# A change to a kernel

A Trainium2 kernel in raw Bass. Each change is traced through the code before it is run; then its result is given, and at the end why.

## The inputs

From the reference program:

~~~python
kernel_name = 'mk_seq_preln_d2_jaxref_r8_5d52ce'
~~~

The reference program's inputs, by name, type and shape:

~~~text
L0_attn_x: float32 [2, 512, 512]
L0_attn_wq: float32 [512, 512]
L0_attn_bq: float32 [512]
L0_attn_wk: float32 [512, 128]
L0_attn_bk: float32 [128]
L0_attn_wv: float32 [512, 128]
L0_attn_bv: float32 [128]
L0_ffn_w1: float32 [1376, 512]
L0_ffn_w2: float32 [1376, 512]
L0_ffn_w3: float32 [512, 1376]
L1_attn_W_in: float32 [2048, 512]
L1_attn_conv_w: float32 [1024, 4]
L1_attn_conv_b: float32 [1024]
L1_attn_Wx: float32 [64, 1024]
L1_attn_dt_ln_w: float32 [32]
L1_attn_b_ln_w: float32 [16]
L1_attn_c_ln_w: float32 [16]
L1_attn_Wdt: float32 [1024, 32]
L1_attn_dt_bias: float32 [1024]
L1_attn_A: float32 [1024, 16]
L1_attn_D_param: float32 [1024]
L1_attn_W_out: float32 [512, 1024]
L1_ffn_base_w: float32 [512, 512]
L1_ffn_base_b: float32 [512]
L1_ffn_A: float32 [64, 512]
L1_ffn_B: float32 [16, 512, 64]
L1_ffn_router_w: float32 [16, 512]
~~~

## The kernel

This version passes the check below. Parts that the changes do not touch are left out, as marked.

~~~python
import itertools
import math
from contextlib import ExitStack
import numpy as np
import concourse.bass as bass
from concourse import mybir
F32 = mybir.dt.float32
BF16 = mybir.dt.bfloat16
U32 = mybir.dt.uint32
ALU = mybir.AluOpType
ACT = mybir.ActivationFunctionType
AXX = mybir.AxisListType.X
P = 128
NB, S, E = 2, 512, 512
NT = NB * S // P
TS_ = S // P
EC = E // P
BANK = 512
H, KV, HD = 32, 8, 16
REP = H // KV
GC = (REP + 1) * HD
QK = KV * GC
NG = NB * KV
PARTS = 6
KROWS = PARTS * HD
HF = 1376
NH = -(-HF // P)
BLK = 64
# ... lines 29 to 38 stand in the diff
    mixed = [x for pair in itertools.zip_longest(b, a[LEAD:]) for x in pair if x is not None]
    return a[:LEAD] + mixed
ORDER = interleave()
FIRST = {LATE[u]: t for t, (u, i) in enumerate(ORDER) if i == 0}
LAST = {LATE[u]: t for t, (u, i) in enumerate(ORDER) if i == EDGES_N - 1}
TURN = [sum(v % 2 == u % 2 for v, _ in ORDER[:t]) for t, (u, i) in enumerate(ORDER)]
W3_EARLY_AFTER = {0: (0, 1), 1: (2, 3)}
Y_RANGES = ((0, 4), (4, 6), (6, 8), (8, 10), (10, NH))
NR = len(Y_RANGES)
Y_BEHIND = {(W12, 5): [(0, 0), (0, 1)], (W12, 6): [(0, 2)], (W12, 7): [(0, 3), (0, 4)], (W12, 8): [(0, 5)],
            (W12, 9): [(0, 6)], (W12, 10): [(0, 7)]}
Y_BEHIND.update({(W3, k): [(k - 1, i) for i in range(NT)] for k in range(2, len(PAIRS))})
def plan():
# ... lines 52 to 58 stand in the diff
        turned = pe
        for rng, i in Y_BEHIND.get(unit, ()):
            pe += part * (Y_RANGES[rng][1] - Y_RANGES[rng][0])
            at_["out", rng, i] = after(pe) + 2
        if m == W12:
            pe = max(pe, turned + copies)
            for b in range(NB):
                pe += gate_up
                at_["gate", k, b] = after(pe) + 2
                at_["hidden", k, b] = after(pe) + 3
            if k in W3_EARLY_AFTER:
# ... lines 70 to 76 stand in the diff
NK = DC * NB
PER = NS // 2
NQ = NK * PER
BQ_ = DC * PER
POOL_P = (3, 7)
BY_POOL = [q for q in range(NQ) if q % PER in POOL_P]
RANK = [sum(p % PER not in POOL_P for p in range(q)) for q in range(NQ + 1)]
# ... lines 84 to 105 left out
STEPS = NF4[1:] - NF4[:-1]
# ... lines 107 to 122 left out
SIGNS = sign_args()
CONSTS = {}
def constants():
    at, parts = 0, []
# ... lines 127 to 146 left out
    put("edge_bias", np.tile(np.array([c for _, c in SIGNS], np.float32), (P, 1)))
# ... lines 148 to 152 left out
def build(nc, x, cst, wqkv, bqkv, w1, w2, w3, w_in, conv, wx, lnw, wdt, acol, w_out, base_w, base_b, lora_a, lora_b, out):
    ctx = ExitStack()
    with ctx:
        sem = lambda name: ctx.enter_context(nc.semaphore(name))
        arena = ctx.enter_context(nc.sbuf_tensor("arena", [P, 53200], F32))
        psum = ctx.enter_context(nc.psum_tensor("psum", [P, 8 * BANK], F32))
        def at(off, n, rows=P):
            return arena[0:rows, off:off + n]
        def at16(off, n, rows=P):
            return arena[0:rows, off:off + n // 2].bitcast(BF16)
        def bank(b, n=1, rows=P):
            return psum[0:rows, b * BANK:(b + n) * BANK]
        X = at(0, NT * E).rearrange("p (i e) -> p i e", e=E)
        XNT = at(4096, EC * NB * S).rearrange("p (c t) -> p c t", c=EC)
        NCST = CONST.shape[1]
        C = at(8192, NCST)
        const = lambda name, rows=P: C[0:rows, CONSTS[name][0]:CONSTS[name][0] + CONSTS[name][1]]
# ... lines 170 to 176 left out
        XN = at(small + 144, 2 * E).rearrange("p (k e) -> p k e", e=E)
        R0 = small + 144 + 1024
        ident = const("ident")
        o = R0
        WQ = at(o, EC * 768).rearrange("p (c n) -> p c n", c=EC); o += EC * 768
        BQ = at(o, 768); o += 768
        R = at(o, NT * QK).rearrange("p (i n) -> p i n", i=NT); o += NT * QK
        V1 = at(o, NT * KV * 32).rearrange("p (i k d) -> p i k d", i=NT, k=KV); o += NT * KV * 32
        QC = at(o, QK).rearrange("p (h d) -> p h d", d=HD); o += QK
        QS = at(o, QK).rearrange("p (h d) -> p h d", d=HD); o += QK
        SKW = TS_ * 5 * KROWS
        SK = at16(o, 2 * SKW).rearrange("p (k t s q d) -> p k t s q d", k=2, t=TS_, s=5, d=HD)
        SKF = at16(o, 2 * SKW).rearrange("p (k t s c) -> p k t s c", k=2, t=TS_, s=5); o += SKW
# ... lines 190 to 196 stand in the diff
        MSF = at16(o, 64).rearrange("p (k t c) -> p k t c", k=2, t=TS_); o += 32
        MTS = at16(o, 2 * S).rearrange("p (k t) -> p k t", k=2); o += S
        REC = at(o, 16).rearrange("p (t j) -> p t j", j=REP); o += 16
        TMP = at(o, TS_ * REP * HD).rearrange("p (t j d) -> p t j d", t=TS_, j=REP); o += TS_ * REP * HD
        assert o <= 39460, o
        o = R0
        HT = at(o, NH * NB * S).rearrange("p (h t) -> p h t", h=NH); o += NH * NB * S
        DQ3 = at(o, NH * E).rearrange("p (h e) -> p h e", h=NH); o += NH * E
        DQT = at(o, 2 * 2 * E).rearrange("p (k w c h) -> p k w c h", k=2, w=2, c=EC); o += 2 * 2 * E
        SG = at(o, NB * S); o += NB * S
        NMARK = 4
        MARK = at(o, NMARK * 2 * E).rearrange("p (k n) -> p k n", k=NMARK); o += NMARK * 2 * E
        NACC = at(o, 2 * 2 * E).rearrange("p (k n) -> p k n", k=2); o += 4 * E
        DQ = at(o, 2 * 2 * E).rearrange("p (k w e) -> p k w e", k=2, w=2); o += 4 * E
        assert o <= 39460, o
# ... lines 212 to 218 stand in the diff
        RING = 4
        WR = at(46504, RING * 2 * E).rearrange("p (k w e) -> p k w e", k=RING, w=2)
        o = 46504 + RING * 2 * E
        ETERM = at(o, 4 * BANK).rearrange("p (k n) -> p k n", k=2); o += 4 * BANK
        AM = at(o, RING * 4 * 16).rearrange("p (k q n) -> p k q n", k=RING, q=4); o += RING * 64
        assert o <= 53200, o
        U = at(R0, DC * NB * S).rearrange("p (b c t) -> p b c t", b=NB, c=DC)
        BR = at(R0 + 8192, NS * S).rearrange("p (n t) -> p n t", n=NS)
        CR = at(R0 + 16384, NS * S).rearrange("p (n t) -> p n t", n=NS)
        o = R0 + 24576
# ... lines 229 to 235 left out
        WO = at(42024, 4 * E).rearrange("p (c n) -> p c n", c=4)
# ... lines 237 to 240 left out
        AC = at(46376, P)
# ... lines 242 to 248 left out
        CP = at(51240, DC * 7).rearrange("p (c n) -> p c n", n=7)
# ... lines 250 to 276 left out
        init_done = sem("init_done")
        ln_var, ln_rstd, ln_xn, ln_tr, ln_ev = (sem(n) for n in ("ln_var", "ln_rstd", "ln_xn", "ln_tr", "ln_ev"))
        qkv_done, rope_read, rope_done, v_done = (sem(n) for n in ("qkv_done", "rope_read", "rope_done", "v_done"))
# ... lines 280 to 282 left out
        st_ps, exp_done, pv_done, os_ev, et_tr, et_used, x_attn = (
            sem(n) for n in ("st_ps", "exp_done", "pv_done", "os_ev", "et_tr", "et_used", "x_attn"))
        am_done, w3_v, e_term, e_add, w3_dq, w3_tr, w3_ev, mark_done = (
            sem(n) for n in ("am_done", "w3_v", "e_term", "e_add", "w3_dq", "w3_tr", "w3_ev", "mark_done"))
        edge_done = [sem("edge_done_a"), sem("edge_done_b")]
        nf_v, dq_done, dq_tr, dq_ev, gu_ps, silu_done, ht_done, y_ps, x_ffn = (
            sem(n) for n in ("nf_v", "dq_done", "dq_tr", "dq_ev", "gu_ps", "silu_done", "ht_done", "y_ps", "x_ffn"))
# ... lines 290 to 305 left out
        dve_step, act_step, pool_step = sem("dve_step"), sem("act_step"), sem("pool_step")
        ROWS_LD = 2 * REP * 16
        class Steps:
            def __init__(self, eng, s):
                self.eng, self.s, self.n = eng, s, 0
            def step(self, ins):
                self.n += 1
                ins.then_inc(self.s, 1)
                return self.n
            def wait(self, n=None):
                self.eng.wait_ge(self.s, self.n if n is None else n)
        block = ctx.enter_context(nc.Block())
# ... lines 318 to 324 stand in the diff
            if m == W12:
                return WR[0:ht_rows(k), k % RING]
            lo = PAIRS[k][0] * P
            return W3G[:, :, lo:lo + sum(ht_rows(p) for p in PAIRS[k])]
        def like(buf, unit):
            m, k = unit
            if m == W12:
                return buf[0:ht_rows(k)].rearrange("p (w e) -> p w e", w=2)
            n = sum(ht_rows(p) for p in PAIRS[k])
            return buf[:, 0:4 * n].rearrange("p (g h) -> p g h", g=4)
        def half_of(a, w):
            n = a.shape[1] // 2
            return a[:, n * w:n * w + n]
        STEP_SUM = float(np.float32(float(NF4[0]) + float(STEPS.astype(np.float64).sum()) / 2))
        @block.sync
        def _(sp):
            xv = x.rearrange("(i p) e -> p i e", p=P)
            sp.dma_start(X[:, 0:TS_, :], xv[:, 0:TS_, :]).then_inc(ld_x[0], 16)
            sp.dma_start(C, cst).then_inc(ld_const, 16)
            sp.dma_start(WQ, wqkv.rearrange("(c p) n -> p c n", p=P)).then_inc(ld_qkv, 16)
            sp.dma_start(BQ, bqkv.broadcast_to([P, 768])).then_inc(ld_qkv, 16)
            sp.dma_start(X[:, TS_:NT, :], xv[:, TS_:NT, :]).then_inc(ld_x[1], 16)
            def load_w12(h):
                n = ht_rows(h)
# ... lines 349 to 357 stand in the diff
                for m in range(2):
                    for j in range(REP):
                        sp.dma_start(QT[KROWS + m:KROWS + m + 1, g % 4, j, :],
                                     MTS[REP * m + j:REP * m + j + 1, g % 2, :]).then_inc(ld_rows, 16)
            for h in range(RING, NH):
                sp.wait_ge(dq_done, 2 * (h - RING + 1))
                load_w12(h)
            sp.wait_ge(dq_done, 2 * NH)
# ... lines 366 to 371 left out
            sp.wait_ge(w3_tr, NH)
            sp.dma_start(AC, acol).then_inc(ld_ac, 16)
            wo = w_out.rearrange("(c p) n -> p c n", p=P)
            def spread(buf, p, b, x, done):
                rows = ROWS[b, x, 2 * p:2 * p + 2, :].rearrange("n t -> (n t)").unsqueeze(0)
                sp.dma_start(buf[:, 2 * p:2 * p + 2, :].rearrange("p n t -> p (n t)"), rows.broadcast_to([P, 2 * S])).then_inc(done[p], 16)
# ... lines 378 to 382 left out
            def next_rows(p):
                q = BQ_ - PER + p
                if q in BY_POOL:
                    sp.wait_ge(dbp_done, BY_POOL.index(q) + 1)
# ... lines 387 to 425 left out
            sp.dma_start(BB, base_b.broadcast_to([P, E])).then_inc(ld_moe, 16)
# ... lines 427 to 432 left out
        def _(dve):
            own = Steps(dve, dve_step)
            def statistics(k, half):
# ... lines 436 to 445 left out
                for i in tiles:
                    own.wait(n - TS_ + 1 + i % TS_)
                    m = own.step(V.bn_aggr(MV[:, i, :], ST6[:, i, :]))
                own.wait(m)
                V.tensor_scalar(VARE[:, tiles[0]:tiles[0] + TS_], MV[:, tiles[0]:tiles[0] + TS_, 1], 1e-5, None,
                                ALU.add).then_inc(ln_var, 1)
            def normalise(k, tiles=range(NT)):
                for i in tiles:
# ... lines 454 to 457 left out
                    V.tensor_scalar(XN[:, i % 2, :], X[:, i, :], MV[:, i, 0:1], RSTD[:, i:i + 1],
                                    ALU.subtract, ALU.mult).then_inc(ln_xn, 1)
            V.memset(V1, 0.0).then_inc(init_done, 1)
            dve.wait_ge(init_done, 1)
            V.memset(V1[:, :, :, HD:HD + 1], 1.0).then_inc(init_done, 1)
            V.memset(QT[KROWS:KROWS + 2, :, REP, :], 1.0).then_inc(init_done, 1)
            statistics(0, 0)
            dve.wait_ge(ld_const, 16)
            V.tensor_copy(identb, ident).then_inc(init_done, 1)
# ... lines 467 to 469 left out
            def rope(i):
                base = (i % 2) * 2 * BANK
# ... lines 472 to 475 left out
                own.wait()
# ... lines 477 to 483 left out
                V.tensor_tensor(QS, ps, sin, ALU.mult).then_inc(rope_read, 1)
                dve.wait_ge(rope_read, i + 1)
                r = R[:, i, :].rearrange("p (h d) -> p h d", d=HD)
                V.tensor_tensor(r[:, :, 0:HD // 2], QC[:, :, 0:HD // 2], QS[:, :, HD // 2:HD], ALU.subtract)
                V.tensor_tensor(r[:, :, HD // 2:HD], QS[:, :, 0:HD // 2], QC[:, :, HD // 2:HD], ALU.add)\
                 .then_inc(rope_done, 1)
            def w3_prepare(part):
                blocks = W3F.rearrange("p (n k) -> p n k", k=BLK)
# ... lines 492 to 495 left out
                elif part == 2:
                    own.wait()
                    own.step(V.tensor_copy(AMX.rearrange("p g b -> p (g b)").rearrange("p (n k) -> p n k", k=2),
                                           AM3[:, 0, :].unsqueeze(2).broadcast_to([P, 86, 2])))
                    own.step(V.tensor_scalar(AM3[:, 1, :], AM3[:, 0, :], 0.0, None, ALU.is_equal))
                    own.wait()
                    own.step(V.tensor_tensor(AM3[:, 2, :], AM3[:, 0, :], AM3[:, 1, :], ALU.add))
                    own.wait()
                    own.step(V.reciprocal(AM3[:, 3, :], AM3[:, 2, :]))
                else:
                    half = slice(43 * (part - 3), 43 * (part - 3) + 43)
                    own.wait()
                    V.tensor_tensor(blocks[:, half], blocks[:, half],
                                    AM3[:, 3, half].unsqueeze(2).broadcast_to([P, 43, BLK]), ALU.mult).then_inc(w3_v, 1)
            def prepare(h):
                n = ht_rows(h)
                am = AM[0:n, h % RING]
                raw = WR[0:n, h % RING].rearrange("p w e -> p (w e)").rearrange("p (b k) -> p b k", k=BLK)
                dve.wait_ge(ld_w12[h % RING], 32 * (h // RING + 1))
                if h >= RING:
                    dve.wait_ge(dq_done, 2 * (h - RING + 1))
                own.step(V.tensor_reduce(am[:, 0, :], raw, AXX, ALU.max, apply_absolute_value=True))
                own.wait()
                own.step(V.tensor_scalar(am[:, 1, :], am[:, 0, :], 0.0, None, ALU.is_equal))
                own.wait()
# ... lines 521 to 526 stand in the diff
                    v = WR[:, 0, w, :].rearrange("p (b k) -> p b k", k=BLK)
                    V.tensor_tensor(v, v, AM[:, 0, 3, w * (E // BLK):(w + 1) * (E // BLK)].unsqueeze(2)
                                    .broadcast_to([P, E // BLK, BLK]), ALU.mult).then_inc(nf_v, 1)
            for i in range(NT):
                rope(i)
                if i < 2:
                    normalise(0, (TS_ + 2 + i,))
                if i == 1:
                    prepare(0)
# ... lines 536 to 538 left out
            def row_max(g, t, j):
                if t == 0 and j == 0 and g >= 2:
                    dve.wait_ge(ms_ready, g - 1)
                n = (g * TS_ + t) * REP + j
# ... lines 543 to 551 left out
            def finish(g):
                b, kv = g // KV, g % KV
# ... lines 554 to 556 left out
                    dve.wait_ge(et_used, g)
                    dve.wait_ge(x_attn, g)
                own.step(V.reciprocal(REC, o_ps[:, :, :, HD]))
                own.wait()
                V.tensor_tensor(TMP, o_ps[:, :, :, 0:HD],
                                REC.unsqueeze(3).broadcast_to([P, TS_, REP, HD]), ALU.mult).then_inc(et_used, 1)
# ... lines 563 to 568 stand in the diff
                        if 0 <= n + 2 < NG:
                            row_max(n + 2, t, j)
                        if j == 0 and t and 0 <= n + 3 < NG:
                            evac_stack(n + 3, t - 1)
                        if j == 0 and t == 0 and 0 <= n - 2:
                            finish(n - 2)
# ... lines 575 to 590 stand in the diff
                mark, acc = like(MARK[:, t % NMARK], unit), like(NACC[:, u % 2], unit)
                dve.wait_ge(mark_done, t + 1)
                step = float(STEPS[i]) / 2
                if i == 0:
                    if u >= 2 and LATE[u - 2][0] == W12:
                        dve.wait_ge(dq_done, 2 * (LATE[u - 2][1] + 1))
                    elif u >= 2:
                        dve.wait_ge(w3_dq, sum(len(PAIRS[p]) for p in range(LATE[u - 2][1] + 1)))
                    V.tensor_scalar(acc, mark, step, STEP_SUM, ALU.mult, ALU.add).then_inc(done, 2)
                elif ORDER[t - 1][0] != u:
                    dve.wait_ge(done, 2 * k)
                    V.scalar_tensor_tensor(acc, mark, step, acc, ALU.mult, ALU.add).then_inc(done, 2)
                else:
                    for w in range(2):
                        part = half_of(acc, w)
                        dve.wait_ge(done, 2 * k - 1 + w)
                        V.scalar_tensor_tensor(part, half_of(mark, w), step, part, ALU.mult, ALU.add).then_inc(done, 1)
            def scale_codes(h, acc):
                n, am = ht_rows(h), AM[0:ht_rows(h), h % RING]
                for w in range(2):
                    if h >= 2:
                        dve.wait_ge(dq_tr, 2 * (h - 2) + w + 1)
                    dst = DQ[0:n, h % 2, w].rearrange("p (b k) -> p b k", k=BLK)
                    src = acc[:, w].rearrange("p (b k) -> p b k", k=BLK)
                    scale = am[:, 0, w * (E // BLK):(w + 1) * (E // BLK)].unsqueeze(2).broadcast_to([n, E // BLK, BLK])
                    V.tensor_tensor(dst, src, scale, ALU.mult).then_inc(dq_done, 1)
            def w3_finish_early(h):
                n = ht_rows(h)
                per = P // (BLK // 2)
                nb = n // (BLK // 2)
                w = W3G[:, :, h * P:h * P + n].rearrange("p g (b k) -> p g b k", k=BLK // 2)
                V.tensor_tensor(w, w, AMX[:, :, per * h:per * h + nb].unsqueeze(3).broadcast_to([P, 4, nb, BLK // 2]),
                                ALU.mult).then_inc(w3_dq, 1)
            def w3_finish(k, acc):
                per, at_ = P // (BLK // 2), 0
                for p in PAIRS[k]:
                    n = ht_rows(p)
                    nb = n // (BLK // 2)
                    src = acc[:, :, at_:at_ + n].rearrange("p g (b k) -> p g b k", k=BLK // 2)
                    dst = W3G[:, :, p * P:p * P + n].rearrange("p g (b k) -> p g b k", k=BLK // 2)
                    scale = AMX[:, :, per * p:per * p + nb].unsqueeze(3).broadcast_to([P, 4, nb, BLK // 2])
                    V.tensor_tensor(dst, src, scale, ALU.mult).then_inc(w3_dq, 1)
                    at_ += n
            def hidden(h, b):
                n, t = ht_rows(h), slice(b * S, b * S + S)
                dve.wait_ge(silu_done, 2 * h + b + 1)
                V.tensor_tensor(HT[0:n, h, t], SG[0:n, t], bank(4 + b)[0:n], ALU.mult).then_inc(ht_done, 1)
            def out_tile(rng, i):
                n = NT * rng + i
                dve.wait_ge(y_ps, n + 1)
# ... lines 641 to 650 stand in the diff
                w3_finish_early(p)
            def finish_unit(unit):
                u = LATE.index(unit)
                dve.wait_ge(edge_done[u % 2], 2 * (TURN[LAST[unit]] + 1))
                if unit[0] == W12:
                    scale_codes(unit[1], like(NACC[:, u % 2], unit))
                else:
                    w3_finish(unit[1], like(NACC[:, u % 2], unit))
            for t in range(LATE_STEPS + 1):
                if t < LATE_STEPS:
                    edge(t)
# ... lines 662 to 668 stand in the diff
                        prepare(h)
                for h, b in itertools.product(range(NH), range(NB)):
                    if t + 1 == AT["hidden", h, b]:
                        hidden(h, b)
                for rng, j in itertools.product(range(NR), range(NT)):
                    if t + 1 == AT["out", rng, j]:
                        out_tile(rng, j)
            for rng in range(1, NR):
                for i in range(NT):
                    if AT["out", rng, i] > LATE_STEPS + 1:
# ... lines 679 to 684 left out
            def convolve(j):
                b, c = divmod(j, DC)
# ... lines 687 to 690 left out
                own.step(V.tensor_scalar(cv, ps, CP[:, c, KC - 1:KC], CP[:, c, KC:KC + 1], ALU.mult, ALU.add))
                for lag in range(1, KC):
                    own.wait()
                    ins = V.scalar_tensor_tensor(cv[:, lag:S], ps[:, 0:S - lag], CP[:, c, KC - 1 - lag:KC - lag],
                                                 cv[:, lag:S], ALU.mult, ALU.add)
# ... lines 696 to 699 left out
            def scaled_rows(b):
                dve.wait_ge(rr_done, b + 1)
                dve.wait_ge(ss_ev, b + 1)
                V.scalar_tensor_tensor(PN[b], SS, LW[:, 0:1], RMS, ALU.mult, ALU.mult).then_inc(pn_done, 1)
# ... lines 704 to 707 left out
            def clear(b):
                V.memset(psum[:, b * BANK:b * BANK + 1], 0.0).then_inc(zero_done, 1)
            def times_b(q):
# ... lines 711 to 717 left out
                if r >= 2:
                    dve.wait_ge(scan_done, RANK.index(r - 1))
                V.tensor_tensor(DB[:, r % 2], bank(0).unsqueeze(1).broadcast_to([P, 2, S]), BR[:, 2 * p:2 * p + 2, :], ALU.mult)\
                 .then_inc(dbu_done, 1)
            def scan(q):
                if q % PER in POOL_P:
                    dve.wait_ge(dbp_done, BY_POOL.index(q) + 1)
# ... lines 725 to 731 left out
                V.tensor_tensor_scan(HF_[:, q % HN, :], bank(2 + 2 * (q % 2), 2), db.rearrange("p n t -> p (n t)"), 0.0,
                                     ALU.mult, ALU.add).then_inc(scan_done, 1)
            def gate(k):
# ... lines 735 to 737 left out
                V.tensor_tensor(U[:, b, c, :], bank(YS), GT, ALU.mult).then_inc(y_done, 1)
# ... lines 739 to 775 left out
            V.tensor_tensor(X, X, BB.unsqueeze(1).broadcast_to([P, NT, E]), ALU.add).then_inc(bias_done, 1)
# ... lines 777 to 781 left out
            own.wait()
# ... lines 783 to 785 left out
            own.wait()
            own.step(V.reciprocal(r8(2), r8(1)))
            own.wait()
            own.step(V.tensor_tensor(OH1, PB, rb(r8(2), NE), ALU.mult))
            own.wait()
            for i in range(NT):
                own.step(V.max(V8[:, i, :], OH1[:, i, :]))
            for i in range(NT):
                own.wait()
                own.step(V.max_index(I8[:, i, :], V8[:, i, :], OH1[:, i, :]))
            own.wait()
            own.step(V.tensor_copy(IF, I8[:, :, 0:2]))
            own.step(V.tensor_tensor(r8(3), V8[:, :, 0], V8[:, :, 1], ALU.add))
            own.wait()
            own.step(V.tensor_scalar(r8(0), r8(3), 1e-6, None, ALU.add))
            own.wait()
            own.step(V.reciprocal(r8(1), r8(0)))
            own.wait()
            own.step(V.tensor_scalar(r8(2), r8(1), 0.5, None, ALU.mult))
            own.wait()
            own.step(V.tensor_tensor(ROUTE_W, V8[:, :, 0:2], rb(r8(2), 2), ALU.mult))
            iota = const("iota").unsqueeze(1).broadcast_to([P, NT, NE])
            for k, oh in enumerate((OH1, OH2)):
                own.wait()
                own.step(V.tensor_tensor(oh, iota, rb(IF[:, :, k], NE), ALU.is_equal))
                own.wait()
                own.step(V.tensor_tensor(oh, oh, rb(ROUTE_W[:, :, k], NE), ALU.mult))
            own.wait()
            own.step(V.tensor_tensor(PB, OH1, OH2, ALU.add))
            own.wait()
            def low_rank(i):
                if i >= 2:
                    dve.wait_ge(z_tr, i - 1)
                V.tensor_tensor(Z[:, i % 2], PB[:, i, :].unsqueeze(2).broadcast_to([P, NE, RR]),
                                LG[:, i, 0:RR].unsqueeze(1).broadcast_to([P, NE, RR]), ALU.mult).then_inc(z_done, 1)
# ... lines 821 to 828 left out
        def _(pool):
            own = Steps(pool, pool_step)
            def rstd(k):
                for half in range(2):
                    pool.wait_ge(ln_var, 2 * k + half + 1)
                    G_.tensor_tensor(RSTD[:, TS_ * half:TS_ * half + TS_], VARE[:, TS_ * half:TS_ * half + TS_],
                                     const("mhalf"), ALU.pow).then_inc(ln_rstd, 1)
            pool.wait_ge(ld_const, 16)
            rstd(0)
            def sums(lo, hi):
                for s in range(lo, hi):
                    u, i = divmod(s, EDGES_N)
                    if i:
                        k = adds_after(s)
                        pool.wait_ge(e_term, s + 1)
                        if k > 1:
                            pool.wait_ge(e_add, k - 1)
                        acc = like(EACC[u % 2], EARLY[u])
                        dst = codes(EARLY[u]) if i == EDGES_N - 1 else acc
                        G_.tensor_tensor(dst, acc, like(ETERM[:, s % 2], EARLY[u]), ALU.add).then_inc(e_add, 1)
            def stack(g, part):
                b, kv = g // KV, g % KV
                r = R[:, TS_ * b:TS_ * b + TS_, GC * kv:GC * kv + GC].rearrange("p t (s d) -> p t s d", d=HD)
                sk = SK[:, g % 2]
                q, k = sk[:, :, 0:REP], sk[:, :, REP]
                if part == 0:
# ... lines 855 to 860 left out
                    own.wait()
                    own.step(G_.tensor_tensor(RES, r, sk[:, :, :, 0, :], ALU.subtract))
                elif part == 1:
                    own.wait()
                    own.step(G_.tensor_copy(sk[:, :, :, 4, :], RES))
                    own.wait()
                    own.step(G_.tensor_tensor(LO, RES, sk[:, :, :, 4, :], ALU.subtract))
                elif part == 2:
                    for dst, src in ((1, 0), (2, 0), (3, 4)):
                        own.step(G_.tensor_copy(q[:, :, :, dst, :], q[:, :, :, src, :]))
                else:
                    for dst, src in ((1, 4), (3, 0), (5, 0)):
                        own.step(G_.tensor_copy(k[:, :, dst, :], k[:, :, src, :]))
                    own.wait()
                    own.step(G_.tensor_copy(q[:, :, :, 5, :], LO[:, :, 0:REP]))
                    own.wait()
                    G_.tensor_copy(k[:, :, 2, :], LO[:, :, REP]).then_inc(sk_ready, 1)
            def split_max(g):
                pool.wait_ge(max_read, TS_ * REP * (g + 1))
                if g >= 2:
                    pool.wait_ge(mt_tr, g - 1)
                own.step(G_.tensor_copy(MS[:, g % 2, :, 0, :], MX[:, g % 2]))
# ... lines 883 to 890 stand in the diff
                        stack(n + 4, t)
                    sums(early(SLOT(n, t)), early(SLOT(n, t) + 1))
                if 0 <= n + 2 < NG:
                    split_max(n + 2)
            s0 = early(SLOT(NG, TS_))
            rstd(1)
            sums(s0, EARLY_STEPS)
            rstd(2)
            def times_u(k):
                b, c = divmod(k, DC)
# ... lines 901 to 904 left out
                G_.tensor_tensor(DU[:, k % 2, :], D[k % 2], U[:, b, c, :], ALU.mult).then_inc(du_done, 1)
            def pool_times_b(q):
                k, p, i = q // PER, q % PER, BY_POOL.index(q)
# ... lines 908 to 914 left out
                G_.tensor_tensor(DBP, DU[:, k % 2, :].unsqueeze(1).broadcast_to([P, 2, S]), BR[:, 2 * p:2 * p + 2, :], ALU.mult)\
                  .then_inc(dbp_done, 1)
            def times_c(q):
# ... lines 918 to 925 left out
                G_.tensor_tensor(G[q % GN], HF_[:, q % HN, :], CR[:, 2 * p:2 * p + 2, :].rearrange("p n t -> p (n t)"), ALU.mult)\
# ... lines 927 to 936 left out
            rstd(3)
        @block.scalar
        def _(act):
            own = Steps(act, act_step)
            def evac_ln(k, tiles=range(NT)):
                for i in tiles:
# ... lines 943 to 948 stand in the diff
                if i < TS_ - 1:
                    evac_ln(0, (TS_ + 1 + i,))
                act.wait_ge(rope_read, i + 1)
# ... lines 952 to 957 stand in the diff
                n = 2 * step + q
                act.wait_ge(st_ps, n + 1)
# ... lines 960 to 996 stand in the diff
                if i == 0 and unit[0] == W12:
                    act.wait_ge(nf_v, unit[1] + 2)
                if t >= NMARK:
                    act.wait_ge(edge_done[ORDER[t - NMARK][0] % 2], 2 * (TURN[t - NMARK] + 1))
                src = codes(unit)
                A.activation(like(MARK[:, t % NMARK], unit), src, ACT.Sign, scale=float(SIGNS[i][0]),
                             bias=const("edge_bias", src.shape[0])[:, i:i + 1]).then_inc(mark_done, 1)
            for n in range(-3, NG + 1):
                for t in range(TS_):
                    if 0 <= n < NG:
                        exps(TS_ * n + t, 0)
                    signs(early(SLOT(n, t)), early(SLOT(n, t) + 1))
                    if t == 1 and 0 <= n + 1 < NG:
# ... lines 1010 to 1012 left out
                        A.activation(MTS[0:2 * REP, (n + 1) % 2, :], bank(7)[0:2 * REP].bitcast(BF16)[:, 0:S], ACT.Copy)\
                         .then_inc(mt_ev, 1)
                    if 0 <= n < NG:
                        exps(TS_ * n + t, 1)
                    if t == 0:
                        if n >= 1:
                            act.wait_ge(pv_done, TS_ * n)
                            if n >= 3:
                                act.wait_ge(et_tr, n - 2)
                            A.activation(OS[:, (n - 1) % 2, :], bank(6), ACT.Copy).then_inc(os_ev, 1)
            signs(early(SLOT(NG, TS_)), EARLY_STEPS)
            for t in range(2):
                mark(t)
            evac_ln(1)
            def evac_w12(h):
                n = ht_rows(h)
                for w in range(2):
# ... lines 1030 to 1032 left out
                    A.activation(DQT[:, h % 2, w, :, 0:n], bank(w).rearrange("p (c h) -> p c h", c=EC)[:, :, 0:n], ACT.Copy)\
                     .then_inc(dq_ev, 1)
            def silu(h, b):
                n = ht_rows(h)
                act.wait_ge(gu_ps, 2 * h + b + 1)
                if h:
                    act.wait_ge(ht_done, 2 * (h - 1) + b + 1)
                A.activation(SG[0:n, b * S:b * S + S], bank(2 + b)[0:n], ACT.Silu).then_inc(silu_done, 1)
            def evac_w3(p):
                m = ht_rows(p)
                act.wait_ge(w3_tr, p + 1)
                A.activation(DQ3[0:m, p, :].rearrange("p (j q r) -> p j r q", j=2, r=2),
                             bank(p % 2)[0:m].rearrange("p (j r q) -> p j r q", j=2, r=2), ACT.Copy).then_inc(w3_ev, 1)
# ... lines 1046 to 1052 stand in the diff
                        for p in PAIRS[k]:
                            evac_w3(p)
                for h in range(NH):
                    if t == AT.get(("copy_early", h)):
                        for p in W3_EARLY_AFTER[h]:
                            evac_w3(p)
                    for b in range(NB):
                        if t == AT["gate", h, b]:
                            silu(h, b)
            evac_ln(2)
            def silu_u(j):
                b, c = divmod(j, DC)
                act.wait_ge(conv_done, j + 1)
                A.activation(U[:, b, c, :], CV[:, j % 2, :], ACT.Silu).then_inc(u_done, 1)
            def squares(b):
                act.wait_ge(ssm_ps, b + 1)
                if b:
                    act.wait_ge(pn_done, b)
                A.activation(SQ, bank((5, YS)[b])[0:SP_], ACT.Square).then_inc(sq_done, 1)
                A.activation(SS, bank((5, YS)[b])[0:SP_], ACT.Copy).then_inc(ss_ev, 1)
            def root(b):
                act.wait_ge(ms_ps, b + 1)
                own.step(A.activation(RMS, bank((DT, MISC)[b])[0:SP_], ACT.Ln, bias=const("eps", SP_)))
                own.wait()
                A.activation(RMS, RMS, ACT.Exp, scale=-0.5).then_inc(rr_done, 1)
            def silu_gate(k):
# ... lines 1079 to 1083 left out
                A.activation(GT, bank(DT), ACT.Silu).then_inc(gs_done, 1)
                A.preload_act_table_set("natural_log_exp_and_others")
            def diagonal(k):
                if k:
                    act.wait_ge(ysum, PER * (k - 1) + 1)
                A.activation(DIAG, ident, ACT.Copy, scale=CP[:, k % DC, 6:7]).then_inc(diag_done, 1)
            def softplus(k, part):
                bias = CP[:, k % DC, 5:6]
                if part == 0:
# ... lines 1093 to 1095 left out
                    A.activation(D[k % 2], bank(DT), ACT.Relu, bias=bias).then_inc(mx_done, 1)
                    act.wait_ge(mx_done, k + 1)
                    A.activation(bank(DT), bank(DT), ACT.Abs, bias=bias).then_inc(abs_done, 1)
# ... lines 1099 to 1101 left out
                else:
                    own.wait()
                    A.activation(bank(DT), bank(DT), ACT.Ln, bias=const("one")).then_inc(sp_done, 1)
            def decay(q, h):
                k, n = q // PER, 2 * (q % PER) + h
                at_ = (2 + 2 * (q % 2) + h) * BANK
# ... lines 1108 to 1111 left out
                A.activation(psum[:, at_ + h:at_ + S], D[k % 2][:, h:S], ACT.Exp,
                             scale=AC[:, NS * (k % DC) + n:NS * (k % DC) + n + 1]).then_inc(da_done, 1)
# ... lines 1114 to 1151 left out
            for i in range(NT):
                act.wait_ge(lg_ps, i + 1)
                A.activation(LG[:, i, :], bank(4 + i % 2)[:, 0:LC], ACT.Copy).then_inc(lg_ev, 1)
            act.wait_ge(lg_sub, 1)
            A.activation(PB, PB, ACT.Exp).then_inc(lg_exp, 1)
# ... lines 1157 to 1163 left out
        def _(pe):
# ... lines 1165 to 1175 left out
            for i in range(NT):
                pe.wait_ge(ln_ev, i + 1)
                if i >= 2:
                    pe.wait_ge(rope_read, i - 1)
                    pe.wait_ge(v_done, i - 1)
# ... lines 1181 to 1192 left out
            def turn_stack(g, r):
# ... lines 1194 to 1196 left out
                dst = bank(7)[0:KROWS].bitcast(BF16)
# ... lines 1198 to 1216 left out
            def score_cols(g, t, q):
                pe.wait_ge(ld_rows, ROWS_LD * (g + 1))
                n = 2 * (g * TS_ + t) + q
                if n >= 2:
                    pe.wait_ge(exp_done, n - 1)
# ... lines 1222 to 1224 left out
                mm.then_inc(st_ps, 1)
            def values(step):
                g, t = step // TS_, step % TS_
                pe.wait_ge(exp_done, 2 * step + 2)
# ... lines 1229 to 1233 left out
                mm.then_inc(pv_done, 1)
# ... lines 1235 to 1241 left out
            pe.wait_ge(init_done, 4)
            pe.wait_ge(rope_read, NT)
            pe.wait_ge(v_done, NT)
# ... lines 1245 to 1260 left out
            pe.wait_ge(os_ev, NG)
            transpose_ln(1)
            def turn_w12(h):
                n = ht_rows(h)
                for w in range(2):
                    pe.wait_ge(dq_done, 2 * h + w + 1)
                    if h and w == 0:
                        pe.wait_ge(dq_ev, 2 * h)
                        pe.wait_ge(w3_ev, W3_BEFORE[h])
# ... lines 1270 to 1272 left out
            def turn_w3(p):
                n = ht_rows(p)
# ... lines 1275 to 1282 left out
            def out_part(rng, i):
                k, (lo, hi) = NT * rng + i, Y_RANGES[rng]
                pe.wait_ge(ht_done, 2 * hi)
                pe.wait_ge(w3_ev, hi)
# ... lines 1287 to 1290 left out
                for h in range(lo, hi):
                    n = ht_rows(h)
                    mm = T.matmul(bank(6 + k % 2), HT[0:n, h, i * P:i * P + P], DQ3[0:n, h, :],
                                  start=(h == lo), stop=(h == hi - 1))
                mm.then_inc(y_ps, 1)
            def gate_up(h):
                n = ht_rows(h)
                pe.wait_ge(dq_ev, 2 * (h + 1))
                if h == 0:
                    pe.wait_ge(ln_ev, 2 * NT)
                for b in range(NB):
                    if h:
                        pe.wait_ge(ht_done, 2 * (h - 1) + b + 1)
                    for w in range(2):
                        for c in range(EC):
# ... lines 1306 to 1312 stand in the diff
                    for p in PAIRS[k]:
                        turn_w3(p)
                for rng, i in Y_BEHIND.get((m, k), ()):
                    out_part(rng, i)
                if m == W12:
                    gate_up(k)
                    for p in W3_EARLY_AFTER.get(k, ()):
# ... lines 1320 to 1325 left out
            def to_u(j, part):
                b, c = divmod(j, DC)
# ... lines 1328 to 1334 left out
            def to_ssm(j):
                b, c = divmod(j, DC)
# ... lines 1337 to 1340 left out
            def mean_square(b):
                pe.wait_ge(sq_done, b + 1)
                pe.wait_ge(ss_ev, b + 1)
                T.matmul(bank((DT, MISC)[b])[0:SP_], const("mean", SP_), SQ, start=True, stop=True).then_inc(ms_ps, 1)
# ... lines 1345 to 1449 left out
            def base(i):
# ... lines 1451 to 1507 left out
~~~

## The check

Each version is built for the chip and then run in the instruction-level simulator with its race detector on. The run must end, and the outputs must be finite and agree with the reference within bounds. A version can fail by a data race, a semaphore race, a deadlock, NaN or inf, wrong values, a read of memory that it has not written, or a refusal by the build. The simulator fills memory that was never written with NaN and refuses most reads of bytes that still belong to an earlier tile.

## Change 1, to the kernel above

~~~diff
--- before.py
+++ after.py
@@ -29,10 +29,12 @@
 EDGES_N = 15
 W12, W3 = range(2)
 PAIRS = [tuple(range(p, min(p + 2, NH))) for p in range(0, NH, 2)]
-EARLY = [(W12, 0), (W3, 0), (W3, 1)]
-LATE = [(W12, h) for h in range(1, NH)] + [(W3, k) for k in range(2, len(PAIRS))]
+EARLY = [(W12, 0), (W12, 1), (W3, 0), (W3, 1)]
+FIRST_W12 = [(W12, 0), (W12, 1)]
+LATE = [(W12, h) for h in range(2, NH)] + [(W3, k) for k in range(2, len(PAIRS))]
 EARLY_STEPS = EDGES_N * len(EARLY)
 LATE_STEPS = EDGES_N * len(LATE)
+EARLY_QKV = 12
 LEAD = 8
 def interleave():
     a, b = ([(u, i) for u in range(k, len(LATE), 2) for i in range(EDGES_N)] for k in range(2))
@@ -52,7 +54,7 @@
     step, turn, copies, gate_up, part = 1.55, 2.8, 3.5, 7.8, 0.97
     at_, pe = {}, 0.0
     after = lambda us: math.ceil(us / step)
-    for unit in [(W12, 0)] + LATE:
+    for unit in FIRST_W12 + LATE:
         m, k = unit
         pe = max(pe, (LAST.get(unit, -2) + 2) * step) + turn
         at_["copy", unit] = after(pe) + 2
@@ -70,7 +72,8 @@
                 at_["copy_early", k] = after(pe) + 3
     return at_
 AT = plan()
-W3_BEFORE = {h: sum(len(PAIRS[k]) for m, k in LATE[:LATE.index((W12, h))] if m == W3) + 2 * min(h, 2) for h in range(1, NH)}
+W3_BEFORE = {h: sum(len(PAIRS[k]) for m, k in LATE[:LATE.index((W12, h))] if m == W3) + 4 for h in range(2, NH)}
+W3_BEFORE[1] = 2
 DI, NS, RK, KC = 1024, 16, 32, 4
 DC = DI // P
 SP_ = 80
@@ -190,7 +193,8 @@
         RES = at(o, TS_ * GC).rearrange("p (t s d) -> p t s d", t=TS_, d=HD); o += TS_ * GC
         LO = at16(o, TS_ * GC).rearrange("p (t s d) -> p t s d", t=TS_, d=HD); o += TS_ * GC // 2
         QT = at16(o, 4 * 5 * S).rearrange("p (k s t) -> p k s t", k=4, s=5); o += 4 * 5 * S // 2
-        PR = at(o, 3 * REP * S).rearrange("p (k j t) -> p k j t", k=3, j=REP); o += 3 * REP * S
+        PR = at(o, 3 * REP * S).rearrange("p (k j t) -> p k j t", k=3, j=REP)
+        EMARK_QKV = at(o, 4 * BANK).rearrange("p (k n) -> p k n", k=2); o += 3 * REP * S
         OS = at(o, 2 * S).rearrange("p (k t) -> p k t", k=2); o += 2 * S
         MX = at(o, 32).rearrange("p (k t j) -> p k t j", k=2, t=TS_); o += 32
         MS = at16(o, 64).rearrange("p (k t m j) -> p k t m j", k=2, t=TS_, m=2)
@@ -212,7 +216,7 @@
         AM3 = at(39460, 4 * 86).rearrange("p (q n) -> p q n", q=4)
         AMX = at(39804, 172).rearrange("p (g b) -> p g b", g=4)
         EACC = [at(39976, 2 * BANK), at(R0 + 11008, 2 * BANK)]
-        EMARK = at(R0, 4 * BANK).rearrange("p (k n) -> p k n", k=2)
+        EMARK = [at(R0, 4 * BANK).rearrange("p (k n) -> p k n", k=2), EMARK_QKV]
         W3F = at(41000, 4 * HF)
         W3R = at(41000, 4 * HF).rearrange("p (j r h) -> p j r h", j=2, r=2)
         W3G = at(41000, 4 * HF).rearrange("p (g h) -> p g h", g=4)
@@ -318,7 +322,7 @@
         V, A, G_, T = nc.vector, nc.scalar, nc.gpsimd, nc.tensor
         ht_rows = lambda h: min(P, HF - h * P)
         SLOT = lambda n, t: TS_ * (n + 3) + t
-        early = lambda slot: min(max(0, slot) * EARLY_STEPS // SLOT(NG - 1, 0), EARLY_STEPS)
+        early = lambda slot: min(EARLY_QKV + max(0, slot) * (EARLY_STEPS - EARLY_QKV) // SLOT(NG - 1, 0), EARLY_STEPS)
         adds_after = lambda s: (EDGES_N - 1) * (s // EDGES_N) + s % EDGES_N
         def codes(unit):
             m, k = unit
@@ -349,9 +353,10 @@
                 sp.dma_start(WR[0:n, h % RING, 0, :], w1[h * P:h * P + n, :]).then_inc(ld_w12[h % RING], 16)
                 sp.dma_start(WR[0:n, h % RING, 1, :], w2[h * P:h * P + n, :]).then_inc(ld_w12[h % RING], 16)
             load_w12(0)
+            load_w12(1)
             sp.dma_start(W3F.rearrange("p (j n) -> p j n", j=2),
                          w3.rearrange("(j p r) h -> p j (r h)", p=P, r=2)).then_inc(ld_w3, 16)
-            for h in range(1, RING):
+            for h in range(2, RING):
                 load_w12(h)
             for g in range(NG):
                 sp.wait_ge(mt_ev, g + 1)
@@ -521,6 +526,12 @@
                 own.step(V.tensor_tensor(am[:, 2, :], am[:, 0, :], am[:, 1, :], ALU.add))
                 own.wait()
                 V.reciprocal(am[:, 3, :], am[:, 2, :]).then_inc(am_done, 1)
+            def scaled(h):
+                n = ht_rows(h)
+                b3 = WR[0:n, h % RING].rearrange("p w (b k) -> p (w b) k", k=BLK)
+                dve.wait_ge(am_done, h + 1)
+                V.tensor_tensor(b3, b3, AM[0:n, h % RING, 3].unsqueeze(2).broadcast_to([n, 2 * E // BLK, BLK]), ALU.mult)\
+                 .then_inc(nf_v, 1)
             def first_tile():
                 dve.wait_ge(am_done, 1)
                 for w in range(2):
@@ -563,6 +574,8 @@
                 dve.wait_ge(et_used, g + 1)
                 xs = X[:, TS_ * b:TS_ * b + TS_, REP * HD * kv:REP * HD * kv + REP * HD]
                 V.tensor_tensor(xs, xs, TMP.rearrange("p t j d -> p t (j d)"), ALU.add).then_inc(x_attn, 1)
+            prepare(1)
+            scaled(1)
             for n in range(-3, NG + 2):
                 for t in range(TS_):
                     for j in range(REP):
@@ -575,16 +588,10 @@
                     if n == NG - 1:
                         if t == 0:
                             statistics(1, 0)
-                        else:
+                        elif t > 1:
                             prepare(t)
             dve.wait_ge(et_tr, NG)
             dve.wait_ge(pv_done, NG * TS_)
-            def scaled(h):
-                n = ht_rows(h)
-                b3 = WR[0:n, h % RING].rearrange("p w (b k) -> p (w b) k", k=BLK)
-                dve.wait_ge(am_done, h + 1)
-                V.tensor_tensor(b3, b3, AM[0:n, h % RING, 3].unsqueeze(2).broadcast_to([n, 2 * E // BLK, BLK]), ALU.mult)\
-                 .then_inc(nf_v, 1)
             def edge(t):
                 u, i = ORDER[t]
                 unit, k, done = LATE[u], TURN[t], edge_done[u % 2]
@@ -641,10 +648,11 @@
                 if rng:
                     dve.wait_ge(x_ffn, n - NT + 1)
                 V.tensor_tensor(X[:, i, :], X[:, i, :], bank(6 + n % 2), ALU.add).then_inc(x_ffn, 1)
-            scaled(1)
+            scaled(2)
             statistics(1, 1)
-            dve.wait_ge(e_add, EDGES_N - 1)
-            scale_codes(0, codes((W12, 0)))
+            for m, h in FIRST_W12:
+                dve.wait_ge(e_add, (EDGES_N - 1) * (h + 1))
+                scale_codes(h, codes((m, h)))
             normalise(1)
             dve.wait_ge(e_add, (EDGES_N - 1) * len(EARLY))
             for p in range(4):
@@ -662,7 +670,7 @@
                 for unit in LATE:
                     if t == LAST[unit] + 1:
                         finish_unit(unit)
-                for h in range(2, NH):
+                for h in range(3, NH):
                     if t == max(0, FIRST[W12, h] - 8):
                         scaled(h)
                     if h >= 4 and t == FIRST[W12, h] - 12:
@@ -883,8 +891,10 @@
                 own.wait()
                 G_.tensor_tensor(MS[:, g % 2, :, 1, :], MX[:, g % 2], MS[:, g % 2, :, 0, :], ALU.subtract)\
                   .then_inc(ms_ready, 1)
+            sums(0, EARLY_QKV // 2)
             for part in range(4):
                 stack(0, part)
+            sums(EARLY_QKV // 2, EARLY_QKV)
             for n in range(-3, NG + 1):
                 for t in range(TS_):
                     if n + 4 < NG:
@@ -943,6 +953,40 @@
                     act.wait_ge(ln_tr, NT * k + i + 1)
                     A.activation(XNT[:, :, i * P:i * P + P], bank(6 + i % 2).rearrange("p (c t) -> p c t", c=EC), ACT.Copy)\
                      .then_inc(ln_ev, 1)
+            made = {}
+            emark = lambda s: EMARK[s < EDGES_N][:, s % 2]
+            def sign(s):
+                u, i = divmod(s, EDGES_N)
+                unit = EARLY[u]
+                if i == 0 and unit[0] == W12:
+                    act.wait_ge(nf_v, unit[1] + 2)
+                if i == 0 and unit[0] == W3:
+                    act.wait_ge(w3_v, 2)
+                if s >= 2:
+                    act.wait_ge(e_term, s - 1)
+                src = codes(unit)
+                made[s] = own.step(A.activation(like(emark(s), unit), src, ACT.Sign, scale=float(SIGNS[i][0]),
+                                                bias=const("edge_bias", src.shape[0])[:, i:i + 1]))
+            def signs(lo, hi):
+                for s in range(lo, hi):
+                    u, i = divmod(s, EDGES_N)
+                    if s == 0:
+                        sign(0)
+                    if s + 1 < EARLY_STEPS and s + 1 != EDGES_N:
+                        sign(s + 1)
+                    if s == EDGES_N:
+                        sign(s)
+                    own.wait(made[s])
+                    if i == 0:
+                        dst = EACC[u % 2]
+                        if u >= 2:
+                            act.wait_ge(e_add, (EDGES_N - 1) * (u - 1))
+                    else:
+                        dst = ETERM[:, s % 2]
+                        if s >= 3:
+                            act.wait_ge(e_add, adds_after(s - 2))
+                    A.activation(like(dst, EARLY[u]), like(emark(s), EARLY[u]), ACT.Copy,
+                                 scale=float(STEPS[i]) / 2, bias=0.0 if i else STEP_SUM).then_inc(e_term, 1)
             evac_ln(0, range(TS_ + 1))
             act.wait_ge(init_done, 4)
             for i in range(NT):
@@ -952,6 +996,8 @@
                 base = (i % 2) * 2 * BANK + QK
                 A.activation(V1[:, i, :, 0:HD], psum[:, base:base + KV * HD].rearrange("p (k d) -> p k d", d=HD), ACT.Copy)\
                  .then_inc(v_done, 1)
+                if i >= 2:
+                    signs(EARLY_QKV * (i - 2) // (NT - 2), EARLY_QKV * (i - 1) // (NT - 2))
             def exps(step, q):
                 if q == 0 and step >= 3:
                     act.wait_ge(pv_done, step - 2)
@@ -960,37 +1006,6 @@
                 A.activation(PR[:, step % 3, 2 * q:2 * q + 2, :],
                              bank(2 + 2 * q, 2).rearrange("p (j t) -> p j t", j=2), ACT.Exp, scale=HD ** -0.5)\
                  .then_inc(exp_done, 1)
-            made = {}
-            def sign(s):
-                u, i = divmod(s, EDGES_N)
-                unit = EARLY[u]
-                if s == 0:
-                    act.wait_ge(nf_v, 2)
-                if i == 0 and unit[0] == W3:
-                    act.wait_ge(w3_v, 2)
-                if s >= 2:
-                    act.wait_ge(e_term, s - 1)
-                src = codes(unit)
-                made[s] = own.step(A.activation(like(EMARK[:, s % 2], unit), src, ACT.Sign, scale=float(SIGNS[i][0]),
-                                                bias=const("edge_bias", src.shape[0])[:, i:i + 1]))
-            def signs(lo, hi):
-                for s in range(lo, hi):
-                    u, i = divmod(s, EDGES_N)
-                    if s == 0:
-                        sign(0)
-                    if s + 1 < EARLY_STEPS:
-                        sign(s + 1)
-                    own.wait(made[s])
-                    if i == 0:
-                        dst = EACC[u % 2]
-                        if u >= 2:
-                            act.wait_ge(e_add, (EDGES_N - 1) * (u - 1))
-                    else:
-                        dst = ETERM[:, s % 2]
-                        if s >= 3:
-                            act.wait_ge(e_add, adds_after(s - 2))
-                    A.activation(like(dst, EARLY[u]), like(EMARK[:, s % 2], EARLY[u]), ACT.Copy,
-                                 scale=float(STEPS[i]) / 2, bias=0.0 if i else STEP_SUM).then_inc(e_term, 1)
             def mark(t):
                 u, i = ORDER[t]
                 unit = LATE[u]
@@ -1046,7 +1061,7 @@
             for t in range(2, max(AT.values()) + 1):
                 if t < LATE_STEPS:
                     mark(t)
-                for m, k in [(W12, 0)] + LATE:
+                for m, k in FIRST_W12 + LATE:
                     if t == AT["copy", (m, k)] and m == W12:
                         evac_w12(k)
                     if t == AT["copy", (m, k)] and m == W3:
@@ -1306,7 +1321,7 @@
                             mm = T.matmul(bank(2 + 2 * w + b)[0:n], DQT[:, h % 2, w, c, 0:n], XNT[:, c, b * S:b * S + S],
                                           start=(c == 0), stop=(c == EC - 1))
                     mm.then_inc(gu_ps, 1)
-            for m, k in [(W12, 0)] + LATE:
+            for m, k in FIRST_W12 + LATE:
                 if m == W12:
                     turn_w12(k)
                 else:
~~~

### Trace

1. Hunks in order.
 - EARLY gains (W12,1); LATE begins at h=2; FIRST_W12 and EARLY_QKV=12 are new.
 - plan(), the scalar copy loop and the tensor loop iterate FIRST_W12+LATE; W3_BEFORE is re-based.
 - EMARK_QKV aliases the first 2048 words of PR (3·4·512 = 6144 words); EMARK becomes a list of two.
 - `early` starts at 12.
 - sync loads W12 tile 1 before W3F.
 - vector: `scaled` moves up, `prepare(1)` and `scaled(1)` precede the attention loop, `prepare(t)` runs for t>1, `scaled(2)` follows the loop, `scale_codes` runs for h=0,1, the late loop runs from h=3.
 - gpsimd: sums(0,6), stack(0,*), sums(6,12).
 - scalar: sign/signs move up, with calls inside the rope loop for i≥2.

2. Parities of LATE. NH = ceil(1376/128) = 11 and PAIRS has 6 entries. Old LATE: 10+4 = 14 units; new: 9+4 = 13. interleave splits even and odd positions, 7 and 6 units, and zip_longest filters None. TURN counts same-parity steps, so it follows. `edge` with u≥2 waits by LATE[u-2]: for u=2, LATE[0]=(W12,2), dq_done ≥ 6. That is met once tiles 0, 1 and 2 are scaled, two increments each. For W3 at u≥2, w3_dq sums PAIRS[0..k], counting early pairs from w3_finish_early, p in range(4). Consistent.

3. Does dq_done rise in tile order? scale_codes(0), (1), then late (2), (3)... in finish order. `h >= 2: dq_tr >= 2*(h-2)+w+1`: h=0 and 1 use DQ slots 0 and 1, no wait. Tile 1 is scaled by AM slot 1, whose `am[:,0]` prepare(1) wrote. DQ lies in the phase-two region at R0 past HT (11264), DQ3 (5632), DQT (2048), SG (1024), MARK (4096), NACC (2048): offset 26112 on. DQ slot 1 is at R0+27136..28160.

4. What lies there in phase one? WQ 3072, BQ 768 → 3840; QK = 8·5·16 = 640; R 5120 → 8960; V1 8·8·32 = 2048 → 11008; QC, QS 1280 → 12288; SKW = 4·5·96 = 1920, SK 1920 → 14208; RES 4·80 = 320, LO 160 → 14688; QT 5120 → 19808; PR 6144 → 25952; OS 1024 → 26976; MX 32, MS and so on follow. DQ slot 1 therefore covers MSF/MTS/REC/TMP. Vector waits et_tr ≥ NG and pv_done ≥ NG·TS_ before, and previously DQ slot 0 covered OS/MX as well. MTS (about 27072..27584) is read by sync row DMAs; the exps needed ld_rows for the last group, and pv_done ≥ all follows them. REC and TMP are vector's own, ended by finish with et_used and x_attn. Closed.

5. EACC: u=0 → 39976; u=1 → R0+11008, which is QC/QS/part... 11008..12032 = QC (11008..11648) and QS (11648..12288). Rope on vector uses QC and QS for every i up to 7. Formerly u=1 began deep in the attention loop. When does u=1 start now? s = 15. EARLY_QKV = 12 bounds the rope phase to s ≤ 11, with sign(12) ahead in EMARK_QKV. s=15 falls in the main loop: SLOT(12,... ) NG=16, SLOT(15,0) = 4·18 = 72, EARLY_STEPS = 60; early(slot) = 12 + slot·48//72. Step 15 is issued at slot with early(slot+1) ≥ 16: slot+1 = 6, slot 5. Old u=1 at slot 24ish of 45·slot/72. What orders the write of EACC[1] by scalar after vector's last QS/QC read? Scalar's loop `rope_read` i+1 = 8 covers only up to the multiplies; R writes read QC/QS afterwards, then rope_done. s=15 writes EACC[1] after sign(15), which waits `nf_v ≥ 3`: nf_v third increment is scaled(1), after rope on vector, issued after rope's last subtract/add. Vector completes in order (strict FIFO), scaled(1) waits am_done from prepare(1), whose own.wait chain follows rope. The detector may want a semaphore covering; same-engine in-order completion carries it, as nf_v increments from a later vector instruction. Also any NF for the unit's first read.

6. nf_v count: first_tile incs twice (w=0,1), so 2; scaled(1) → 3; scaled(2) → 4; scalar's `unit[1]+2`: h=1 → 3, h=2 → 4. Good. am_done: prepare(0)→1, prepare(1)→2, prepare(2),(3) at t=2,3 → 3, 4. Good. prepare(h) waits ld_w12[h] ≥ 32: loaded. Formerly prepare(1..3) at n=15.

7. EMARK: first list entry at R0 (WQ, words 0..2047); EMARK_QKV in PR. EMARK_QKV is used for s<15. s=14 is issued at slot 4, since early(5) = 12+5·48//72 = 15. PR is first written by exps at n=0, slot 12. Does the Copy of s=14 finish first? sign(16) waits e_term ≥ 15, so yes. EMARK[0] over WQ is first written at s=15, after scalar passed rope_read ≥ 8, hence after every qkv matmul. Settled.

8. Rope-phase progress. Scalar takes signs(0,2) at i=2 up to (10,12) at i=7, after that tile's v_done. gpsimd adds 0..5, then stack(0), then 6..11. s=8 waits e_add ≥ adds_after(6) = 6, which lies behind stack(0). Even if stack(0) needed all eight ropes, tensor at i=7 needs v_done ≥ 6 only, and that is issued by then. The call of first_tile is left out; its place is not guessed. No stall shows.

9. Late phase: scaled(3) at t=0 (FIRST of the first odd unit is 8); prepare(4) at 23−12 = 11 and scaled(4) at 15. Unit 0 ends at t=21, is finished at 22, and unit 2 starts at 23. The tail a[98..104] is solo and takes the half-width branch. Fine.

10. plan() with the new (W12,1), which now has no LAST entry. Unit (W12,0): pe = 2.8, copy = ceil(1.81)+2 = 4; pe = 2.8+3.5 = 6.3; the two gate_up steps give 14.1 and 21.9. `at_["copy_early", k] = after(pe) + 3` gives ceil(14.13)+3 = 18. Unit (W12,1): `LAST.get(unit, -2)` yields -2, so `(LAST.get(unit, -2) + 2) * step` is 0, pe = 21.9+2.8 = 24.7 and copy = ceil(15.94)+2 = 18. Before the change LAST was 21, giving pe = 38.45 and a copy at 27, well after 18.

11. Both fall at t=18. Does scalar's order within one t matter? The loop `for m, k in FIRST_W12 + LATE` comes first and issues evac_w12(1); only then does `for h in range(NH)` reach `t == AT.get(("copy_early", h))` and issue evac_w3(0), evac_w3(1). On tensor, after gate_up(0) come the early W3 turns 0 and 1, then turn_w12(1), which at w=0 runs `pe.wait_ge(w3_ev, W3_BEFORE[h])` with W3_BEFORE[1] = 2.

12. w3_ev is raised only by evac_w3, which sits behind evac_w12(1) in scalar's in-order stream. evac_w12(1) copies banks 0 and 1 that turn_w12(1) fills; its own wait is in left-out lines, but dq_tr is the tensor-to-evacuation count (scale_codes uses `2 * (h - 2) + w + 1`), so it needs 3. Tensor cannot raise it until w3_ev is 2, which never comes. The Trainium skill's hang page names just this, an unsatisfiable set of semaphore waits. Without that wait the copy would read the wrong bank contents, but such a reading is not what the protocol suggests.

13. Weighing: the aliases in PR, WQ and QC/QS close on e_term, rope_read and nf_v. The cycle between scalar's evac_w12(1) and tensor's turn_w12(1) follows from compile-time numbers, so it holds on every schedule. The forecast is a hang, with scalar and tensor waiting on each other.

Verdict before the run: it deadlocks (chance of passing: 5 in 100).

### Result

The version failed with a data race.

~~~text
RaceCondition: Single-core race (core 0)
READ(arena) without proper synchronization with prior op WRITE(arena) which is DVE instruction #89, but this READ is only synchronized with DVE instructions through #81.
Prior Instruction I-516 : DVE TensorTensor wait:S[am_done]>=2 out=[dt.float32@arena_set+47528:[[53200, 128], [1, 1024]]] in=[dt.float32@arena_set+47528:[[53200, 128], [1, 1024]], dt.float32@arena_set+52760:[[53200, 128], [1, 16], [0, 64]]] op=AluOpType.mult  update:S[nf_v]++1
Current Instruction I-4717 : ACT Activation wait:S[e_term]>=15 out=[dt.float32@arena_set+10768:[[53200, 128], [1, 1024]]] in=[dt.float32@arena_set+47528:[[53200, 128], [1, 1024]], dt.float32@arena_set+8545:[[53200, 128], [1, 1]], 1.5, 0] func=ActivationFunctionType.Sign  update:S[act_step]++1
  Fil
~~~

## Trying a fix

Sign I-4717 reads WR slot 1 (46504 + 1024 = 47528), which DVE I-516, `scaled(1)`, writes with `nf_v`; the read is synchronized only through #81, not #89. Its wait `e_term>=15` marks s=16. In `signs`, at s=15, `sign(s + 1)` stands before the new `if s == EDGES_N: sign(s)`. Thus `sign(16)`, with i=1 and no `nf_v` wait, precedes `sign(15)`, which waits for 3. `sign(15)` has to come first; its wait then covers every later reader. The message is cut after "Fil". The likely deadlock of steps 10 to 12 stands behind this: `copy_early` and tile 1's copy share t=18. Planning the early copy at `after(pe) + 2` gives 17, and a following turn of 2.8 always exceeds one step of 1.55.

~~~diff
--- before.py
+++ after.py
@@ -70,5 +70,5 @@
                 at_["hidden", k, b] = after(pe) + 3
             if k in W3_EARLY_AFTER:
-                at_["copy_early", k] = after(pe) + 3
+                at_["copy_early", k] = after(pe) + 2
     return at_
 AT = plan()
@@ -973,8 +973,8 @@
                     if s == 0:
                         sign(0)
+                    if s == EDGES_N:
+                        sign(s)
                     if s + 1 < EARLY_STEPS and s + 1 != EDGES_N:
                         sign(s + 1)
-                    if s == EDGES_N:
-                        sign(s)
                     own.wait(made[s])
                     if i == 0:
~~~

`sign(15)` now waits `nf_v >= 3` before `sign(16)` reads the tile, and `e_term >= 15` is already issued by s=14, so no cycle arises. The early W3 copies move to t=17 and 31, ahead of the W12 copies at 18 and 33; they need only `turn_w3`, which follows `gate_up` and not the `silu` of the same t. The remaining risk is a left-out wait or an alias in the late phase that the race hid. Chance of passing: 82 in 100.

The patched version passed the check.

The patched version passed; it was not run on a chip. The reordered `sign` calls cure the race, with one added order: scalar waits for `nf_v` before `sign(16)`. The pass fits the `copy_early` edit but does not prove it, since no run tested that hunk alone; it rests on left-out waits in `evac_w12`. It puts `evac_w3` before `silu` at t=17 and 31. Placing the early copies above the `FIRST_W12 + LATE` loop would also break the tie.

## Why change 1 failed

The deciding rule is from the code and message: a wait protects only instructions issued after it. In the kernel before the change, `sign(s + 1)` was guarded only by `s + 1 < EARLY_STEPS`, with no exception at a unit boundary, so signs were issued in step order and each unit's waits came first.

The second fault, likely but shown by no run, has its own rule: an in-order engine must issue what a peer waits for before its own wait for something that the peer does only after that. Before the change the copy of tile 1 stood at t=27 and the early W3 copies of tiles 0 and 1 at 18, which kept that order.

The Trainium skill's overview calls unsynchronised access a real hazard, so a chip could read unscaled weights whenever vector lags; not run.

The trace in hindsight. Step 6 closed nf_v by count alone ("h=1 → 3 ... Good") and step 5 placed the wait on sign(15); neither asked which Sign scalar issues first. Step 7 quoted "sign(16) waits e_term ≥ 15" and said EMARK[0] is first written at s=15. Running `signs` for s = 14 and 15 answers the question.

Step 4 also errs slightly: by its own sums DQ slot 1 starts at 27136, past MSF.

Steps 10 to 12 recount correctly, and the hang is likely. No run showed it, because the race stopped the failing version earlier, and the waits in evac_w12 are left out. The patched version does not have the tie, since copy_early falls at t=17 and the copy of (W12, 1) at 18. Step 13 forecast this hang and did not see the race, which is met far earlier, in the attention phase.

To carry over. When a lookahead loop gets an exception at a unit boundary, list the instructions in issue order around it and check that every read of that unit either comes after the one carrying the unit's first wait or is ordered behind the write by another wait.
